# A change to a kernel

A Trainium2 kernel in raw Bass. Each change is traced through the code before it is run; then its result is given, and at the end why.

## The inputs

From the reference program:

~~~python
kernel_name = 'mk_prb_d2_jaxref_r8_19a2d9'
~~~

The reference program's inputs, by name, type and shape:

~~~text
L0_attn_x: float32 [8, 512, 128]
L0_attn_w_in: float32 [384, 128]
L0_attn_b_in: float32 [384]
L0_attn_w_out: float32 [128, 128]
L0_attn_b_out: float32 [128]
L0_ffn_weight_q: int8 [128, 128]
L0_ffn_weight_scale: float32 [128]
L0_ffn_bias: float32 [128]
L1_attn_Wk: float32 [128, 128]
L1_attn_bk: float32 [128]
L1_attn_Wq: float32 [128, 128]
L1_attn_bq: float32 [128]
L1_attn_Wv: float32 [128, 128]
L1_attn_bv: float32 [128]
L1_ffn_norm_scale: float32 [128]
L1_ffn_w_router: float32 [8, 128]
L1_ffn_w_up: float32 [8, 512, 128]
L1_ffn_w_down: float32 [8, 128, 256]
~~~

## The kernel

This version passes the check below. Parts that the changes do not touch are left out, as marked.

~~~python
from contextlib import ExitStack
import concourse.bass as bass
from concourse import mybir
F32 = mybir.dt.float32
BF16 = mybir.dt.bfloat16
I32 = mybir.dt.int32
U32 = mybir.dt.uint32
ALU = mybir.AluOpType
ACT = mybir.ActivationFunctionType
AX = mybir.AxisListType
P = 128
NB = 8
T = 512
NT = T // P
H = 16
HD = P // H
NA = H // 2
HP = P // 2
NS = T // HP
HG = 4
# ... lines 21 to 24 left out
MAGIC = 12582912.0
# ... lines 26 to 30 left out
MROW = NTERM * HD
HROW = MROW + 2
NA_BANKS = 3
RING = 3
# ... lines 35 to 43 left out
def layer0(nc, ctx, x, w_inT, b_in, bv, w_outT, b_out, wqT, wscale, fbias, x1_dram, buf, later):
    parts_dram = nc.dram_tensor("parts_dram", [NB, 2, 2, NTERM, HP, T], BF16).ap()
    base_dram = nc.dram_tensor("base_dram", [NB, P, NT, P], F32).ap()
    def sb(name, shape, dt=F32):
        return ctx.enter_context(nc.sbuf_tensor(name, shape, dt))
# ... lines 49 to 62 left out
    ident = buf["ident"]
# ... lines 64 to 101 left out
    A = [ctx.enter_context(nc.psum_tensor(f"A{i}", [P, 512], F32)) for i in range(NA_BANKS)]
    SB = [ctx.enter_context(nc.psum_tensor(f"SB{i}", [P, 512], F32)) for i in range(NB_BANKS)]
    PV = ctx.enter_context(nc.psum_tensor("PV", [P, 512], F32))
    misc = ctx.enter_context(nc.psum_tensor("misc", [P, 512], F32))
# ... lines 106 to 118 left out
     pe_xnT, pe_q, pe_k, pe_xqT, pe_ffn, pe_v, pe_A, pe_B, pe_PV, pe_mT, pe_ctx, pe_ctxT, pe_out, pe_bv) = (
# ... lines 120 to 246 left out
    def _(pool):
# ... lines 248 to 255 left out
        for half in range(2):
# ... lines 257 to 259 left out
            pool.affine_select(out=near, in_=near, compare_op=ALU.is_ge, fill=NEG, base=0,
                               pattern=[[1, HP]], channel_multiplier=-1).then_inc(pool_const, 1)
            pool.affine_select(out=far, in_=far, compare_op=ALU.is_ge, fill=NEG, base=0,
                               pattern=[[-1, HP]], channel_multiplier=1).then_inc(pool_const, 1)
        pool.wait_ge(pool_const, 10)
        def rstd_of(g):
            pool.wait_ge(dve_ag, NT * (g + 1))
            pool.tensor_scalar(veps[:], mv[:, :, 1], 1e-5, None, ALU.add).then_inc(pool_ve, 1)
            pool.wait_ge(pool_ve, g + 1)
            pool.tensor_tensor(rstd[:], veps[:], mhalf[:], ALU.pow).then_inc(pool_rs, 1)
        def norm(g):
            pool.wait_ge(pool_rs, g + 1)
            pool.wait_ge(pe_xnT, g)
# ... lines 273 to 275 left out
            for i in range(NT):
                pool.tensor_scalar(xn[:, i, :], xb[:, i, :], mv[:, i, 0:1], rstd[:, i:i + 1],
                                   ALU.subtract, ALU.mult).then_inc(pool_xn, 1)
        def base_x(g):
# ... lines 280 to 282 left out
            pool.tensor_tensor(base0[:], xb[:], xn[:], ALU.add).then_inc(pool_b0, 1)
# ... lines 284 to 290 left out
        def quant_clip(g):
# ... lines 292 to 294 left out
            pool.tensor_scalar(t2[:], t1[:], MAGIC - 128, MAGIC + 127, ALU.max, ALU.min).then_inc(pool_t2, 1)
        def quant_int(g):
# ... lines 297 to 299 left out
            pool.tensor_scalar(xq[:], t2[:], MAGIC, None, ALU.subtract).then_inc(pool_xq, 1)
# ... lines 301 to 306 left out
        def base_ffn(g):
# ... lines 308 to 311 left out
            pool.tensor_tensor(base2[:], base1[:], ffn[:], ALU.add).then_inc(pool_b2, 1)
        def rest(g, which):
# ... lines 314 to 317 left out
            pool.tensor_tensor(out[:], full[:], tile[:, 0, :], ALU.subtract).then_inc(done, 1)
# ... lines 319 to 322 left out
        def third(g, which):
            tile, r, need, done = ((qp, rq, pool_q2, pool_q3), (kp, rk, pool_k2, pool_k3))[which]
            pool.wait_ge(need, g + 1 - which)
            pool.tensor_tensor(tile[:, 2, :], r[:], tile[:, 1, :], ALU.subtract).then_inc(done, 1)
# ... lines 327 to 335 left out
        pool.wait_ge(dve_const, 5)
# ... lines 337 to 364 left out
        pool.affine_select(out=buf["tri"][:], in_=buf["tri"][:], compare_op=ALU.is_gt, fill=0.0, base=0,
                           pattern=[[1, P]], channel_multiplier=-1).then_inc(pool_later, 1)
    @block.scalar
    def _(act):
# ... lines 369 to 371 left out
        def evac_xnT(g):
            act.wait_ge(pe_xnT, g + 1)
            act.activation(xnT[g % 2][:], misc[:], ACT.Copy).then_inc(act_xnT, 1)
        def evac_q(g):
            act.wait_ge(pe_q, g + 1)
# ... lines 377 to 385 left out
        def evac_k(g):
            act.wait_ge(pe_k, g + 1)
# ... lines 388 to 416 left out
        def evac_v(g, odd, par):
            act.wait_ge(pe_v, g + 1)
            if g < 2:
                act.wait_ge(dve_const, 10)
            else:
                act.wait_ge(pe_PV, STEPS * NS * (g - 1))
            vals = v_bank(g)[:].rearrange("p (i b a d) -> p i b a d", i=NT, b=2, a=NA)
            tiles = Va[g % 2][:].rearrange("p (i o) a w -> p i o a w", o=2)
            rows = slice(HP * odd, HP * odd + HP)
            out = tiles[HP * par:HP * par + HP, :, odd, :, 2 * HD * par:2 * HD * par + HD]
            act.activation(out, vals[rows, :, par], ACT.Copy).then_inc(act_v, 1)
# ... lines 428 to 433 left out
        act.wait_ge(pool_const, 6)
# ... lines 435 to 480 left out
    def _(dve):
# ... lines 482 to 488 left out
        def norm(g):
            dve.wait_ge(pool_rs, g + 1)
            if g > 0:
                dve.wait_ge(pe_xnT, g)
# ... lines 493 to 495 left out
            for i in range(NT):
                nc.vector.tensor_scalar(xn[:, i, :], xb[:, i, :], mv[:, i, 0:1], rstd[:, i:i + 1],
                                        ALU.subtract, ALU.mult).then_inc(dve_xn, 1)
        def first_k():
            dve.wait_ge(pe_k, 1)
            nc.vector.tensor_scalar(kf[:], SB[1][:], b_col[:, 1:2], None, ALU.add).then_inc(dve_k, 1)
            nc.vector.tensor_scalar(kp[:, 0, :], SB[1][:], b_col[:, 1:2], None, ALU.add).then_inc(dve_k, 1)
            dve.wait_ge(dve_k, 2)
            nc.vector.tensor_tensor(rk[:], kf[:], kp[:, 0, :], ALU.subtract).then_inc(dve_k, 1)
# ... lines 505 to 507 left out
            nc.vector.tensor_tensor(kp[:, 2, :], rk[:], kp[:, 1, :], ALU.subtract).then_inc(dve_k, 1)
        def absmax(g):
            dve.wait_ge(*normed(g))
            nc.vector.tensor_reduce(amax[:], xn[:], AX.X, ALU.max, apply_absolute_value=True).then_inc(dve_amax, 1)
        def scales(g):
# ... lines 513 to 515 left out
            nc.vector.tensor_scalar(xscale[:], amax[:], 1e-6, 1.0 / 127.0, ALU.max, ALU.mult).then_inc(dve_xs, 1)
            dve.wait_ge(dve_xs, g + 1)
            nc.vector.reciprocal(xrec[:], xscale[:]).then_inc(dve_xr, 1)
        def ffn_out(g, i):
# ... lines 520 to 524 left out
            nc.vector.scalar_tensor_tensor(ffn[:, i, :], ffn_bank(g)[:, i * P:(i + 1) * P], xscale[:, i:i + 1],
                                           ws_row[:], ALU.mult, ALU.mult).then_inc(dve_ffn, 1)
# ... lines 527 to 535 left out
        def max_parts(step):
# ... lines 537 to 541 left out
            nc.vector.tensor_reduce(upper, mneg[:, par, :].unsqueeze(2), AX.X, ALU.max).then_inc(dve_mp, 1)
            dve.wait_ge(dve_mp, 2 * step + 1)
            nc.vector.tensor_tensor(lower, mneg[:, par, :], upper, ALU.subtract).then_inc(dve_mp, 1)
        def context(g, half, bank):
# ... lines 546 to 552 left out
            nc.vector.tensor_tensor(ctxn[:, 2 * half:2 * half + 2, :].rearrange("p q (h d) -> p (q h) d", d=HD),
                                    v[:, :, 0:HD], rec[:, half, :].unsqueeze(2).to_broadcast([P, 2 * H, HD]),
                                    ALU.mult).then_inc(dve_ctx, 1)
        def out_x1(g):
            dve.wait_ge(pe_out, g + 1)
# ... lines 558 to 560 left out
            nc.vector.tensor_tensor(x1s[:].rearrange("p i d -> p (i d)"), misc[:],
                                    base_r[:].rearrange("p i d -> p (i d)"), ALU.add).then_inc(dve_x1, 1)
        def fill(i):
            nc.vector.memset(Ks[i][:].bitcast(F32), ONE_PAIR).then_inc(dve_fill, 1)
        nc.vector.memset(Va[0][:], 0.0).then_inc(dve_const, 1)
# ... lines 566 to 568 left out
        dve.wait_ge(pool_const, 10)
        nc.vector.tensor_copy(ends16[:, 0, :], band[:, 0:HP]).then_inc(dve_const, 1)
        nc.vector.tensor_copy(ends16[:, 1, :], band[:, 4 * HP:5 * HP]).then_inc(dve_const, 1)
# ... lines 572 to 575 left out
        nc.vector.tensor_copy(wq[:], wq8[:].bitcast(mybir.dt.int8)).then_inc(dve_const, 1)
        nc.vector.tensor_copy(bv_wide[:], bv_col[:].to_broadcast([P, P])).then_inc(dve_bv, 1)
        nc.vector.tensor_tensor(fb_row[:], bo_row[:], fb_row[:], ALU.add).then_inc(dve_bv, 1)
# ... lines 579 to 584 left out
        nc.vector.tensor_tensor(bsum_row[:], A[1][:, 0:P], fb_row[:], ALU.add).then_inc(dve_const, 1)
        ag(1)
        nc.vector.memset(Va[1][:], 0.0).then_inc(dve_const, 1)
        dve.wait_ge(dve_const, 6)
        for par in range(2):
            rows, col = slice(HP * par, HP * par + HP), 2 * HD * par + HD
            for i in range(2):
                nc.vector.memset(Va[i][rows, :, :, col:col + 1], 1.0).then_inc(dve_const, 1)
# ... lines 593 to 636 left out
    def _(pe):
        def turn_xn(g, before):
            pe.wait_ge(*normed(g))
            pe.wait_ge(*before)
            for i in range(NT):
                mm = nc.tensor.transpose(misc[:, i * P:(i + 1) * P], xn[:, i, :], ident[:])
            mm.then_inc(pe_xnT, 1)
        def project(g, which, done, before):
            pe.wait_ge(act_xnT, g + 1)
            pe.wait_ge(*before)
# ... lines 647 to 649 left out
        def values(g, before):
            pe.wait_ge(act_xnT, g + 1)
            pe.wait_ge(*before)
            for i in range(NT):
                mm = nc.tensor.matmul(v_bank(g)[:, i * P:(i + 1) * P], xnT[g % 2][:, i * P:(i + 1) * P],
                                      w_in[:, 2 * P:3 * P], start=True, stop=True)
            mm.then_inc(pe_v, 1)
        def turn_xq(g, before):
            pe.wait_ge(pool_xq, g + 1)
            pe.wait_ge(*before)
            out = SB[0][:, 0:256].bitcast(BF16) if g == 0 else misc16
            for i in range(NT):
                mm = nc.tensor.transpose(out[:, i * P:(i + 1) * P], xq[:, i, :], ident16[:])
            mm.then_inc(pe_xqT, 1)
        def ffn_mm(g, before):
            pe.wait_ge(act_xqT, g + 1)
            pe.wait_ge(*before)
            for i in range(NT):
                mm = nc.tensor.matmul(ffn_bank(g)[:, i * P:(i + 1) * P], xqT[:, i * P:(i + 1) * P], wq[:],
                                      start=True, stop=True)
            mm.then_inc(pe_ffn, 1)
        def piece(step, n):
# ... lines 672 to 679 left out
            for r0 in (0, HP):
                rows = slice(r0, r0 + MROW)
                out = HP - r0
                mm = nc.tensor.matmul(A[k % NA_BANKS][out:out + HP, 0:w], Qs[b % RING][rows, a, HP * sub:HP * sub + HP],
                                      Ks[b % RING][rows, a, lo:lo + w], start=True, stop=True,
                                      tile_position=(r0, out))
            mm.then_inc(pe_A, 1)
        def turn_max(step, before):
            pe.wait_ge(dve_mp, 2 * (step + 1))
            pe.wait_ge(*before)
            nc.tensor.transpose(misc16[0:2 * UNITS, 0:P], mp[:, step % 2, :], ident16[:]).then_inc(pe_mT, 1)
        def scores(b, u):
# ... lines 692 to 699 left out
            if k == 0:
# ... lines 701 to 703 left out
                pe.wait_ge(dve_const, 10)
            out = SB[k % NB_BANKS]
            for r0 in (0, HP):
                rows = slice(r0, r0 + HROW)
                nc.tensor.matmul(out[r0:r0 + HP, 0:w], Ks[b % RING][rows, a, HP * sub:HP * sub + HP],
                                 Qs[b % RING][rows, a, lo:lo + w], start=True, stop=True)
            for r0 in (0, HP):
                rows = slice(r0, r0 + HP)
# ... lines 712 to 716 left out
                mm = nc.tensor.matmul(ends, ident16[rows, rows], masks, start=False, stop=True, skip_group_check=True)
            mm.then_inc(pe_B, 1)
        def attend(step, sub):
# ... lines 720 to 727 left out
            for c in range(HG):
                mm = nc.tensor.matmul(PV[32 * c:32 * c + 32, lo:lo + w], Va[b % 2][:, sub, HG * hg + c, :],
                                      Pb[:, group % 4, c, 0:w], start=sub == 0, stop=True, skip_group_check=True,
                                      tile_position=(0, 32 * c))
            mm.then_inc(pe_PV, 1)
        def turn_ctx(g, half, bank, before):
            pe.wait_ge(act_pv, STEPS * (g + 1))
            pe.wait_ge(*before)
            for q in range(2):
                for hg in range(STEPS):
                    k, qb = 2 * q + hg, 2 * half + q
                    mm = nc.tensor.transpose(bank[:, k * P:(k + 1) * P], cs[:, hg, qb * P:(qb + 1) * P], ident[:])
            mm.then_inc(pe_ctx, 1)
        def turn_ctxn(g, before):
            pe.wait_ge(dve_ctx, 2 * (g + 1))
            pe.wait_ge(*before)
            for qb in range(NT):
                mm = nc.tensor.transpose(misc[:, qb * P:(qb + 1) * P], ctxn[:, qb, :], ident[:])
            mm.then_inc(pe_ctxT, 1)
        def out_mm(g):
            pe.wait_ge(act_ctxT, g + 1)
            for i in range(NT):
                mm = nc.tensor.matmul(misc[:, i * P:(i + 1) * P], ctxT[:, i * P:(i + 1) * P], w_out[:],
                                      start=True, stop=True)
            mm.then_inc(pe_out, 1)
        pe.wait_ge(pool_const, 6)
# ... lines 754 to 757 left out
        project(0, 0, pe_q, (act_xnT, 1))
        project(0, 1, pe_k, (act_xnT, 1))
# ... lines 760 to 766 left out
        project(1, 0, pe_q, (act_xnT, 2))
        project(1, 1, pe_k, (act_xnT, 2))
        pe.wait_ge(dve_const, 6)
# ... lines 770 to 780 left out
        for b in range(NB):
            g = b + 2
            for u in range(SLOTS):
# ... lines 784 to 802 left out
                if g < NB:
                    if u == 25:
                        turn_xn(g, (act_mT, STEPS * b + 2))
                    if u == 29:
                        project(g, 0, pe_q, (act_xnT, g + 1))
                    if u == 33:
                        project(g, 1, pe_k, (act_q1, g + 1))
# ... lines 810 to 821 left out
        out_mm(NB - 1)
NE = 8
HID = 256
TOPK = 2
# ... lines 826 to 831 stand in the diff
    def sb(name, shape, dt=F32):
        return ctx.enter_context(nc.sbuf_tensor("l1_" + name, shape, dt))
    buf = {n: sb(n, [P, P]) for n in ("wq", "wk", "bvr")}
    buf["wvr"] = sb("wvr", [P, P + NE])
    buf.update({n: sb(n, [P, 1]) for n in ("bqc", "bkc", "nsc")})
    buf["wr"] = sb("wr", [P, NE])
    buf["ident"] = sb("ident", [P, P])
    buf["tri"] = sb("tri", [P, P], BF16)
    buf["ones"] = sb("ones", [P, P], BF16)
# ... lines 841 to 843 left out
    buf["x1_stored"] = ctx.enter_context(nc.semaphore("x1_stored"))
    return buf
def layer1(nc, ctx, x1, buf, xs, x2b, tab, w_up, w_dn, w_up_in, w_dn_in, banks, after):
    def sb(name, shape, dt=F32):
        return ctx.enter_context(nc.sbuf_tensor(name, shape, dt))
# ... lines 849 to 852 left out
    ident, tri, ones, mhalf, xall = (buf[n] for n in ("ident", "tri", "ones", "mhalf", "xall"))
    bqs = sb("l1_bqs", [P, 1])
    iota8i = sb("iota8i", [P, NE], I32)
    iota8 = sb("iota8", [P, NE])
# ... lines 857 to 867 stand in the diff
    arg = sb("l1_arg", [P, 2, NT])
    inv = [sb(f"l1_inv{i}", [P, 2, NT]) for i in range(2)]
    mhalves = sb("l1_mhalves", [P, 2, NT])
    xn = [sb(f"l1_xn{i}", [P, NT, P]) for i in range(3)]
# ... lines 872 to 894 left out
    S = [sb(f"S{i}", [P, NE], BF16) for i in range(2)]
    msum = sb("msum", [P, NE])
    Re = sb("Re", [P, NT, NE])
    prod = sb("prod", [P, NT, TOPK, NE])
    posf = sb("posf", [P, NT, TOPK])
    pos = [sb(f"pos{i}", [P, NT, TOPK], U32) for i in range(2)]
    pay = [sb(f"pay{i}", [P, TOPK, NT, ROW]) for i in range(2)]
# ... lines 902 to 925 stand in the diff
    act_arg0, act_arg1 = s["arg0"], s["arg1"]
    act_pay1, act_pay2, act_up, act_sq, act_xnT, act_q, act_k, act_exp, act_em, act_bqs = (
# ... lines 928 to 937 stand in the diff
    ISC = float(P) ** -0.5
    block = ctx.enter_context(nc.Block())
    @block.sync
    def _(sp):
# ... lines 942 to 945 left out
        sp.wait_ge(dve_const, 2)
        sp.dma_start(xs[NE * CAP:NE * CAP + P, :], padrow[:]).then_inc(dma_pad_hw, 16)
# ... lines 948 to 952 left out
        sp.wait_ge(dve_fin, 3)
        for e in range(NE):
            row = sp.value_load(padi[0:1, e:e + 1], min_val=0, max_val=NE * CAP - P)
            sp.dma_start(xs[bass.ds(row, P), :], padrow[:]).then_inc(dma_pads, 16)
        sp.wait_ge(dma_pads, 16 * NE)
        sp.wait_ge(dve_fin, FIN)
        for rows in dma_rows:
            sp.wait_ge(rows, 16 * TOPK * NT * NB // 2)
        after["sp"](sp)
    @block.gpsimd
    def _(pool):
        def root_0():
            pool.wait_ge(dve_ag, NT)
            pool.tensor_scalar(arg[:, 0, :], mv[:, :, 1], 1e-5, None, ALU.add).then_inc(pool_ve, 1)
# ... lines 967 to 980 left out
        root_0()
        pool.memset(eps[:, 0:1], 1e-5).then_inc(pool_const, 1)
        pool.memset(eps[:, 1:2], 1e-6).then_inc(pool_const, 1)
# ... lines 984 to 991 stand in the diff
            if g + 1 < NB:
                roots(g + 1, (g + 1) % 2)
            scatter(g, g % 2)
        after["pool"](pool)
    @block.scalar
    def _(act):
# ... lines 998 to 1010 left out
        def evac_xnT(g):
            act.wait_ge(pe_xnT, g + 1)
            act.activation(xnT[:], XV, ACT.Copy).then_inc(act_xnT, 1)
        def evac_q(g, pg):
            act.wait_ge(pe_q, g + 1)
            act.activation(qT[pg][:], QK[:], ACT.Identity, bias=bqs[:, 0:1], scale=ISC).then_inc(act_q, 1)
        def evac_k(g, pg):
            act.wait_ge(pe_k, g + 1)
            act.activation(kT[pg][:], QK[:], ACT.Identity, bias=bkc[:, 0:1]).then_inc(act_k, 1)
# ... lines 1020 to 1023 left out
        def rows_of(g, pg, before):
            act.wait_ge(dma_rows[pg], 16 * TOPK * NT * before)
# ... lines 1026 to 1037 left out
        act.wait_ge(pool_const, NCP)
# ... lines 1039 to 1046 left out
        for g in range(NB):
# ... lines 1048 to 1052 left out
            for kt in range(NT):
                act.wait_ge(dve_max, NT * g + kt + 1)
                act.wait_ge(pe_out, g)
# ... lines 1056 to 1071 left out
    def _(dve):
# ... lines 1073 to 1083 left out
        def norm_of(g):
# ... lines 1085 to 1087 left out
            for i in range(NT):
                nc.vector.tensor_scalar(xn[g % 3][:, i, :], xall[:, g, i, :], mv[:, i, 0:1],
                                        inv[1 - g % 2][:, 0, i:i + 1], ALU.subtract, ALU.mult).then_inc(dve_xn, 1)
        def evac_v(g, pg):
            dve.wait_ge(pe_v, g + 1)
            nc.vector.tensor_tensor(v[pg][:].rearrange("p (b i) d -> p b i d", b=2), blocks[:, :, :, 0:P],
                                    bvr[:].unsqueeze(1).unsqueeze(1).to_broadcast([P, 2, 2, P]), ALU.add)\
                .then_inc(dve_v, 1)
        def route_a(g, pg):
            done = [RA * g]
            def step(ins, wait=True):
                ins.then_inc(dve_ra, 1)
                done[0] = done[0] + 1
                if wait:
                    dve.wait_ge(dve_ra, done[0])
            dve.wait_ge(pe_v, g + 1)
            dve.wait_ge(act_em, g)
            dve.wait_ge(pool_inv, g + 2)
            step(nc.vector.tensor_tensor(sc[:].rearrange("p (b i) e -> p b i e", b=2), blocks[:, :, :, P:P + NE],
                                         inv[pg][:, 1, :].rearrange("p (b i) -> p b i", b=2).unsqueeze(3)
                                         .to_broadcast([P, 2, 2, NE]), ALU.mult))
# ... lines 1109 to 1113 left out
            step(nc.vector.tensor_tensor(oh[pg][:], iota8[:].unsqueeze(1).unsqueeze(1).to_broadcast([P, NT, TOPK, NE]),
                                         ixf[:, :, 0:TOPK].unsqueeze(3).to_broadcast([P, NT, TOPK, NE]), ALU.is_equal))
            step(nc.vector.tensor_tensor(M[pg][:], oh[pg][:, :, 0, :], oh[pg][:, :, 1, :], ALU.add), False)
            step(nc.vector.tensor_tensor(dm[:], mx[:, :, 1], mx[:, :, 0], ALU.subtract))
        def ranks(g, last):
            dve.wait_ge(pe_rank, g + 1)
            if last:
                dve.wait_ge(pe_cnt, 1)
            if not (isinstance(g, int) and g == 0):
                dve.wait_ge(dve_rb, RB * g)
            nc.vector.tensor_tensor(Re[:], RT[:, 0:NT * NE].rearrange("p (i e) -> p i e", e=NE),
                                    ebase[:].unsqueeze(1).to_broadcast([P, NT, NE]), ALU.add).then_inc(dve_rb, 1)
        def route_b(g, p):
            done = [RB * g]
            def step(ins, wait=True):
                ins.then_inc(dve_rb, 1)
                done[0] = done[0] + 1
                if wait:
                    dve.wait_ge(dve_rb, done[0])
# ... lines 1133 to 1135 left out
            step(nc.vector.tensor_tensor(prod[:], oh[p][:], Re[:].unsqueeze(2).to_broadcast([P, NT, TOPK, NE]),
                                         ALU.mult))
            step(nc.vector.tensor_reduce(posf[:], prod[:], AX.X, ALU.add))
            step(nc.vector.tensor_copy(pos[p][:], posf[:]), False)
            step(nc.vector.tensor_reduce(msum[:], M[p][:].rearrange("p i e -> p e i"), AX.X, ALU.add))
            step(nc.vector.tensor_tensor(S[1 - p][:], S[p][:], msum[:], ALU.add), False)
            step(nc.vector.tensor_scalar(dest[:], dest[:], float(TOPK * NT), None, ALU.add))
            dve.wait_ge(act_em, g + 1)
            step(nc.vector.tensor_scalar(den[:], em[:], 1.0, None, ALU.add))
            step(nc.vector.tensor_copy(
                pay[p][:, :, :, P + 1].bitcast(I32).rearrange("p k i -> p i k"),
                dest[:].rearrange("p (i k) -> p i k", k=TOPK)))
            step(nc.vector.reciprocal(pay[p][:, 0, :, P], den[:]))
            step(nc.vector.tensor_tensor(pay[p][:, 1, :, P], em[:], pay[p][:, 0, :, P], ALU.mult), False)
        stat(0)
        nc.vector.memset(padrow[:], 0.0).then_inc(dve_const, 1)
        dve.wait_ge(dve_const, 1)
        nc.vector.memset(padrow[:, P + 1:P + 2].bitcast(I32), TOKENS * TOPK).then_inc(dve_const, 1)
        nc.vector.tensor_scalar(wvr[:, P:P + NE], wr[:], nsc[:, 0:1], None, ALU.mult).then_inc(dve_const, 1)
        norm_of(0)
        stat(1)
        dve.wait_ge(pool_const, NCP)
# ... lines 1158 to 1173 stand in the diff
            fin[0] += 1
            if wait:
# ... lines 1176 to 1202 stand in the diff
                ranks(g, last)
                rows_to_pad()
                route_b(g, p)
            for kt in range(NT):
                dve.wait_ge(pe_S, NT * g + kt + 1)
                dve.wait_ge(act_exp, NT * g)
                nc.vector.tensor_reduce(mneg[:, kt:kt + 1], Sb[kt][:], AX.X, ALU.max, negate=True)\
# ... lines 1210 to 1215 stand in the diff
                dve.wait_ge(act_exp, NT * g + kt + 1)
                dve.wait_ge(pe_out, g)
                nc.vector.reciprocal(srec[:, kt:kt + 1], ssum[:, kt:kt + 1]).then_inc(dve_rec, 1)
                dve.wait_ge(dve_rec, NT * g + kt + 1)
                dve.wait_ge(dve_v, g + 1)
                nc.vector.tensor_scalar(vs[:, kt, :], v[p][:, kt, :], srec[:, kt:kt + 1], ISC, ALU.mult, ALU.mult)\
# ... lines 1222 to 1226 left out
                evac_v(g + 1, o)
                if g + 2 < NB:
                    norm_of(g + 2)
                route_a(g + 1, o)
# ... lines 1231 to 1236 stand in the diff
        def turn(g):
            pe.wait_ge(dve_xn, NT * (g + 1))
            pe.wait_ge(dve_v, g)
            if not (isinstance(g, int) and g == 0):
                pe.wait_ge(dve_ra, RA * (g - 1) + 1)
            for i in range(NT):
                mm = nc.tensor.transpose(XV[:, i * P:(i + 1) * P], xn[g % 3][:, i, :], ident[:])
            mm.then_inc(pe_xnT, 1)
        def rank(g, p, last):
# ... lines 1246 to 1248 left out
            out = RT[:, 0:NT * NE]
            nc.tensor.matmul(out, tri[:], M[p][:].rearrange("p i e -> p (i e)"), start=True, stop=True)
            for j in range(NT - 1):
                nc.tensor.matmul(out[:, (j + 1) * NE:], ones[:], M[p][:, j, :].unsqueeze(1)
                                 .to_broadcast([P, NT - 1 - j, NE]), start=False, stop=True,
                                 skip_group_check=True)
# ... lines 1255 to 1262 stand in the diff
        def q(g):
            pe.wait_ge(act_xnT, g + 1)
            pe.wait_ge(act_k, g)
            nc.tensor.matmul(QK[:], wq[:], xnT[:], start=True, stop=True).then_inc(pe_q, 1)
        def k(g):
            pe.wait_ge(act_q, g + 1)
            nc.tensor.matmul(QK[:], wk[:], xnT[:], start=True, stop=True).then_inc(pe_k, 1)
        def values(g):
            if not (isinstance(g, int) and g == 0):
                pe.wait_ge(dve_rb, RB * (g - 1) + 1)
            for i in range(NT):
                mm = nc.tensor.matmul(blocks[:, i // 2, i % 2, :], xnT[:, i * P:(i + 1) * P], wvr[:],
                                      start=True, stop=True)
            mm.then_inc(pe_v, 1)
        turn(0)
        q(0)
        pe.wait_ge(dve_const, 3)
        values(0)
        k(0)
        for g in range(NB):
# ... lines 1283 to 1287 left out
            pe.wait_ge(act_k, g + 1)
            pe.wait_ge(act_exp, NT * g)
            for kt in range(NT):
                nc.tensor.matmul(Sb[kt][:], kT[p][:, kt * P:(kt + 1) * P], qT[p][:], start=True, stop=True)\
                    .then_inc(pe_S, 1)
# ... lines 1293 to 1298 left out
            pe.wait_ge(dve_vs, NT * (g + 1))
            pe.wait_ge(dve_out, g)
            for i in range(NT):
                for kt in range(NT):
# ... lines 1303 to 1312 stand in the diff
            nc.tensor.matmul(XR[:, 512:512 + P], ident[:], ident[:], start=True, stop=True)
        pe.wait_ge(dve_out, NB)
        after["pe"](pe)
def experts(nc, ctx, xs, yk, x2b, xall, w_up, w_dn, tab, ident, out, banks):
    def sb(name, shape, dt=F32):
        return ctx.enter_context(nc.sbuf_tensor(name, shape, dt))
# ... lines 1319 to 1327 left out
    yb = sb("yb", [P, NB, NT, TOPK, P])
    Sb, XR, QK, OU = banks
    XT, UP, HT, DN = (QK, OU), Sb[0:2], (XR[:, 0:512], XR[:, 512:1024]), Sb[2:4]
    act_table, act_xT, act_silu, act_y, dve_h, dve_hT, dve_res, pe_xT, pe_up, pe_hT, pe_dn = (
        sem("ex_" + n) for n in "table xT silu yo h hT res pxT pup phT pdn".split())
    dma_t = [sem(f"ex_t{i}") for i in range(R)]
    dma_y = [sem(f"ex_y{i}") for i in range(R)]
# ... lines 1335 to 1356 stand in the diff
            pool.wait_ge(act_y, t + 1)
            pool.indirect_dma_start(
                out=yk[:, :], out_offset=bass.IndirectOffsetOnAxis(ap=xt[r][:, P + 1:P + 2].bitcast(U32), axis=0),
                in_=y[r][:], in_offset=None, bounds_check=TOKENS * TOPK - 1, oob_is_err=False)\
                .then_inc(dma_y[r], 16)
    def act_part(act):
# ... lines 1363 to 1370 left out
        act.activation(sg[0][:, 0:1], ident[:, 0:1], ACT.Silu).then_inc(act_table, 1)
        act.wait_ge(act_table, 1)
        evac_xT(0)
        for t in range(NTILES):
            if t + 1 < NTILES:
                evac_xT(t + 1)
            act.wait_ge(pe_up, t + 1)
            if t >= 2:
                act.wait_ge(dve_h, t - 1)
            act.activation(sg[t % 2][:], UP[t % 2][:, HID:2 * HID], ACT.Silu).then_inc(act_silu, 1)
            if t >= 2:
# ... lines 1382 to 1391 stand in the diff
            dve.wait_ge(pe_hT, t + 1)
            nc.vector.tensor_copy(hT[t % 2][:], HT[t % 2][:, 0:HID]).then_inc(dve_hT, 1)
# ... lines 1394 to 1399 stand in the diff
            dve.wait_ge(act_silu, t + 1)
            nc.vector.scalar_tensor_tensor(h[t % 2][:], sg[t % 2][:], xt[t % R][:, P:P + 1], UP[t % 2][:, 0:HID],
# ... lines 1402 to 1415 stand in the diff
            pe.wait_ge(dma_t[r], 16 * (t // R + 1))
            nc.tensor.transpose(XT[t % 2][:, 0:P], xt[r][:, 0:P], ident[:]).then_inc(pe_xT, 1)
        def turn_h(t):
# ... lines 1419 to 1421 left out
            for j in range(2):
                mm = nc.tensor.transpose(HT[t % 2][:, j * P:(j + 1) * P], h[t % 2][:, j * P:(j + 1) * P], ident[:])
            mm.then_inc(pe_hT, 1)
        def down(t, e):
# ... lines 1426 to 1428 left out
            for j in range(2):
                mm = nc.tensor.matmul(DN[t % 2][:, 0:P], hT[t % 2][:, j * P:(j + 1) * P],
                                      w_dn[:, bass.ds(e * 2 + j, 1), :].rearrange("p a d -> p (a d)"),
                                      start=j == 0, stop=j == 1)
            mm.then_inc(pe_dn, 1)
        def expert_of(t):
            return pe.value_load(tab[0:1, 1, t:t + 1], min_val=0, max_val=NE - 1)
        turn(0)
        expert = {0: expert_of(0)}
        for t in range(NTILES):
# ... lines 1439 to 1444 left out
            if t + 1 < NTILES:
# ... lines 1446 to 1451 left out
        turn_h(NTILES - 1)
        for t in (NTILES - 2, NTILES - 1):
            down(t, expert[t])
    return {"sp": sp_part, "pool": pool_part, "act": act_part, "dve": dve_part, "pe": pe_part}
def build(nc, x, w_inT, b_in, bv0, w_outT, b_out, wqT, wscale, fbias, WqT, bq, WkT, bk, WvT, bv, nscale, wrT,
          w_up_in, w_dn_in, out):
    x1 = nc.dram_tensor("x1_dram", [NB, T, P], F32).ap()
    xs = nc.dram_tensor("expert_rows", [NE * CAP + P, ROW], F32).ap()
    yk = nc.dram_tensor("results", [TOKENS * TOPK, P], F32).ap()
    with ExitStack() as outer:
        def sb(name, shape, dt=F32):
            return outer.enter_context(nc.sbuf_tensor(name, shape, dt))
# ... lines 1464 to 1471 left out
        x2b = sb("x2b", [P, NB * NT, P])
        tab = sb("tab", [1, 2, NTILES], I32)
        w_up = sb("w_up", [P, NE, 2 * HID])
        w_dn = sb("w_dn", [P, NE * 2, P])
        with ExitStack() as ctx:
            banks = ([ctx.enter_context(nc.psum_tensor(f"l1_S{i}", [P, 512], F32)) for i in range(NT)],
                     ctx.enter_context(nc.psum_tensor("l1_XR", [P, 1024], F32)),
                     ctx.enter_context(nc.psum_tensor("l1_QK", [P, 512], F32)),
                     ctx.enter_context(nc.psum_tensor("l1_OU", [P, 512], F32)))
            after = experts(nc, ctx, xs, yk, x2b, buf["xall"], w_up, w_dn, tab, buf["ident"], out, banks)
            layer1(nc, ctx, x1, buf, xs, x2b, tab, w_up, w_dn, w_up_in, w_dn_in, banks, after)
# ... lines 1483 to 1488 left out
def kernel(**inputs):
# ... lines 1490 to 1510 left out
    return r.results[0]["out"]
~~~

## The check

Each version is built for the chip and then run in the instruction-level simulator with its race detector on. The run must end, and the outputs must be finite and agree with the reference within bounds. A version can fail by a data race, a semaphore race, a deadlock, NaN or inf, wrong values, a read of memory that it has not written, or a refusal by the build. The simulator fills memory that was never written with NaN and refuses most reads of bytes that still belong to an earlier tile.

## Change 1, to the kernel above

~~~diff
--- before.py
+++ after.py
@@ -826,6 +826,7 @@
 TOKENS = NB * T
 ROW = P + 2
 CAP = TOKENS + P
+NCELL = NB * NE
 NTILES = (TOKENS * TOPK + NE * (P - 1)) // P
 WARM_X = 20
 def layer1_inputs(nc, ctx):
@@ -857,11 +858,11 @@
     ebase = sb("ebase", [P, NE])
     dest_i = sb("dest_i", [P, NT * TOPK], I32)
     dest = sb("dest", [P, NT * TOPK])
-    tile_i = sb("tile_i", [1, NTILES], I32)
-    tile_f = sb("tile_f", [1, NTILES])
-    nine_i = sb("nine_i", [1, NE + 1], I32)
-    nine_f = sb("nine_f", [1, NE + 1])
-    upto = sb("upto", [1, NE, NE])
+    tile_i = sb("tile_i", [P, 1], I32)
+    tile_f = sb("tile_f", [P, 1])
+    tile_row = sb("tile_row", [P, 1])
+    upto = sb("upto", [P, NE, NE])
+    estep = sb("estep", [P, NCELL])
     padrow = sb("padrow", [P, ROW])
     stats = sb("l1_stats", [P, NT, 6])
     mv = sb("l1_mv", [P, NT, 2])
@@ -902,24 +903,26 @@
     cnt = sb("cnt", [P, NE])
     padp = sb("padp", [1, NE])
     padi = sb("padi", [1, NE], I32)
-    nt_a = sb("nt_a", [P, NE])
-    nt_f = sb("nt_f", [P, NE])
-    cprod = sb("cprod", [1, NE, NE])
-    cum = sb("cum", [1, NE])
-    vals = sb("vals", [1, NE + 1])
-    cx = sb("cx", [1, NE])
-    le = sb("le", [1, NTILES, NE])
-    et = sb("et", [1, NTILES])
-    oh9 = sb("oh9", [1, NTILES, NE + 1])
-    pv9 = sb("pv9", [1, NTILES, NE + 1])
-    bt = sb("bt", [1, NTILES])
-    bt2 = sb("bt2", [1, NTILES])
+    nt_a = sb("nt_a", [P, NCELL])
+    nt_f = sb("nt_f", [P, NB + 1, NE])
+    more = sb("more", [P, NB, NE])
+    cprod = sb("cprod", [P, NB, NE, NE])
+    cwithin = sb("cwithin", [P, NB, NE])
+    cbefore = sb("cbefore", [P, NB])
+    cum = sb("cum", [P, NB, NE])
+    back = sb("back", [P, NB, NE])
+    base = sb("base", [P, NCELL + 1])
+    bstep = sb("bstep", [P, NCELL])
+    le = sb("le", [P, NCELL])
+    steps = sb("steps", [P, 2, NCELL])
+    sums = sb("sums", [P, 2])
     Sb, XR, QK, OU = banks
     XV, RT = XR[:, 0:512], XR[:, 512 + 2 * (P + NE):1024]
+    CNT = 64
     blocks = XR[:].rearrange("p (b w) -> p b w", b=2)[:, :, 0:2 * (P + NE)].rearrange("p b (i w) -> p b i w", i=2)
     names = """x pad_hw const cdve ve inv pay1 pay2 up sq arg0 arg1 xnT qT kT exp em bqs
         bn ag xn max v rec vs out ra rb fin
-        p_xnT p_q p_k p_v p_rank p_S p_out p_cnt sc_dma pad_dma""".split()
+        p_xnT p_q p_k p_v p_rank p_S p_out p_cnt p_cols sc_dma pad_dma""".split()
     s = {n: sem("l1s_" + n) for n in names}
     dma_x, dma_pad_hw, dma_up, dma_dn = s["x"], s["pad_hw"], sem("l1s_w_up"), sem("l1s_w_dn")
     pool_const, pool_ve, pool_inv = (s[n] for n in "const ve inv".split())
@@ -928,10 +931,11 @@
         s[n] for n in "pay1 pay2 up sq xnT qT kT exp em bqs".split())
     dve_const, dve_bn, dve_ag, dve_xn, dve_max, dve_v, dve_rec, dve_vs, dve_out, dve_ra, dve_rb, dve_fin = (
         s[n] for n in "cdve bn ag xn max v rec vs out ra rb fin".split())
-    pe_xnT, pe_q, pe_k, pe_v, pe_rank, pe_S, pe_out, pe_cnt = (
-        s[n] for n in "p_xnT p_q p_k p_v p_rank p_S p_out p_cnt".split())
+    pe_xnT, pe_q, pe_k, pe_v, pe_rank, pe_S, pe_out, pe_cnt, pe_cols = (
+        s[n] for n in "p_xnT p_q p_k p_v p_rank p_S p_out p_cnt p_cols".split())
     dma_rows, dma_pads = [sem(f"l1s_rows{i}") for i in range(2)], s["pad_dma"]
-    NCP = 7
+    NCP = 6
+    COLS = 17
     FIN = 18
     RA = 13
     RB = 11
@@ -984,8 +988,7 @@
         pool.memset(mhalves[:], -0.5).then_inc(pool_const, 1)
         pool.iota(iota8i[:], [[1, NE]], base=0, channel_multiplier=0).then_inc(pool_const, 1)
         pool.iota(dest_i[:], [[1, NT * TOPK]], base=0, channel_multiplier=NB * NT * TOPK).then_inc(pool_const, 1)
-        pool.iota(tile_i[:], [[1, NTILES]], base=0, channel_multiplier=0).then_inc(pool_const, 1)
-        pool.iota(nine_i[:], [[1, NE + 1]], base=0, channel_multiplier=0).then_inc(pool_const, 1)
+        pool.iota(tile_i[:], [[1, 1]], base=0, channel_multiplier=1).then_inc(pool_const, 1)
         pool.wait_ge(pool_const, NCP)
         roots(0, 0)
         for g in range(NB):
@@ -1158,16 +1161,25 @@
         nc.vector.tensor_copy(iota8[:], iota8i[:]).then_inc(dve_const, 1)
         nc.vector.tensor_scalar(ebase[:], iota8i[:], float(CAP), None, ALU.mult).then_inc(dve_const, 1)
         nc.vector.tensor_scalar(dest[:], dest_i[:], -float(TOPK * NT), None, ALU.add).then_inc(dve_const, 1)
-        nc.vector.tensor_copy(tile_f[:], tile_i[:]).then_inc(dve_const, 1)
-        nc.vector.tensor_copy(nine_f[:], nine_i[:]).then_inc(dve_const, 1)
         nc.vector.memset(S[0][:], 0.0).then_inc(dve_const, 1)
-        dve.wait_ge(dve_const, 9)
-        nc.vector.tensor_tensor(upto[:], iota8[0:1, :].unsqueeze(1).to_broadcast([1, NE, NE]),
-                                iota8[0:1, :].unsqueeze(2).to_broadcast([1, NE, NE]), ALU.is_le).then_inc(dve_const, 1)
         evac_v(0, 0)
         norm_of(1)
-        dve.wait_ge(dve_const, 10)
+        dve.wait_ge(dve_const, 7)
         route_a(0, 0)
+        def order_constants():
+            nc.vector.tensor_copy(tile_f[:], tile_i[:]).then_inc(dve_const, 1)
+            nc.vector.tensor_scalar(tile_row[:], tile_i[:], float(P), None, ALU.mult).then_inc(dve_const, 1)
+            nc.vector.tensor_tensor(upto[:], iota8[:].unsqueeze(1).to_broadcast([P, NE, NE]),
+                                    iota8[:].unsqueeze(2).to_broadcast([P, NE, NE]), ALU.is_le).then_inc(dve_const, 1)
+            nc.vector.memset(nt_f[:, 0, :], 0.0).then_inc(dve_const, 1)
+            nc.vector.memset(base[:, NCELL:NCELL + 1], float(NE * CAP)).then_inc(dve_const, 1)
+            last_of = estep[:].rearrange("p (b e) -> p b e", e=NE)[:, :, NE - 1:NE]
+            nc.vector.memset(estep[:], 1.0).then_inc(dve_const, 1)
+            dve.wait_ge(dve_const, 13)
+            nc.vector.memset(last_of, 1.0 - NE).then_inc(dve_const, 1)
+            dve.wait_ge(dve_const, 14)
+            nc.vector.memset(estep[:, NCELL - 1:NCELL], 0.0).then_inc(dve_const, 1)
+            dve.wait_ge(dve_const, 15)
         fin = [0]
         def step(ins, wait=True):
             ins.then_inc(dve_fin, 1)
@@ -1176,27 +1188,33 @@
                 dve.wait_ge(dve_fin, fin[0])
         def rows_to_pad():
             dve.wait_ge(pe_cnt, 1)
-            step(nc.vector.tensor_copy(cnt[:], RT[:, 64:64 + NE]))
+            step(nc.vector.tensor_copy(cnt[:], RT[:, CNT + NCELL - NE:CNT + NCELL]))
             step(nc.vector.tensor_tensor(padp[:], cnt[0:1, :], ebase[0:1, :], ALU.add))
             step(nc.vector.tensor_copy(padi[:], padp[:]), False)
         def tables():
-            step(nc.vector.tensor_scalar(nt_a[:], cnt[:], 1.0 / P, (P - 1) / P - (P - 1) / (2 * P), ALU.mult, ALU.add))
-            step(nc.vector.tensor_scalar(nt_f[:], nt_a[:], MAGIC, MAGIC, ALU.add, ALU.subtract))
-            step(nc.vector.tensor_tensor(cprod[:], upto[:], nt_f[0:1, :].unsqueeze(1).to_broadcast([1, NE, NE]), ALU.mult))
-            step(nc.vector.tensor_reduce(cum[:], cprod[:], AX.X, ALU.add))
-            step(nc.vector.tensor_tensor(cx[:], cum[:], nt_f[0:1, :], ALU.subtract))
-            step(nc.vector.scalar_tensor_tensor(vals[:, 0:NE], cx[:], -float(P), ebase[0:1, :], ALU.mult, ALU.add), False)
-            step(nc.vector.memset(vals[:, NE:NE + 1], float(NE * CAP)))
-            step(nc.vector.tensor_tensor(le[:], cum[:].unsqueeze(1).to_broadcast([1, NTILES, NE]),
-                                         tile_f[:].unsqueeze(2).to_broadcast([1, NTILES, NE]), ALU.is_le))
-            step(nc.vector.tensor_reduce(et[:], le[:], AX.X, ALU.add))
-            step(nc.vector.tensor_tensor(oh9[:], nine_f[:].unsqueeze(1).to_broadcast([1, NTILES, NE + 1]),
-                                         et[:].unsqueeze(2).to_broadcast([1, NTILES, NE + 1]), ALU.is_equal))
-            step(nc.vector.tensor_tensor(pv9[:], oh9[:], vals[:].unsqueeze(1).to_broadcast([1, NTILES, NE + 1]), ALU.mult))
-            step(nc.vector.tensor_reduce(bt[:], pv9[:], AX.X, ALU.add))
-            step(nc.vector.scalar_tensor_tensor(bt2[:], tile_f[:], float(P), bt[:], ALU.mult, ALU.add))
-            step(nc.vector.tensor_scalar(tab[:, 0, :], bt2[:], float(NE * CAP), None, ALU.min), False)
-            step(nc.vector.tensor_scalar(tab[:, 1, :], et[:], float(NE - 1), None, ALU.min))
+            step(nc.vector.tensor_scalar(nt_a[:], RT[:, CNT:CNT + NCELL], 1.0 / P, (P - 1) / P - (P - 1) / (2 * P),
+                                         ALU.mult, ALU.add))
+            step(nc.vector.tensor_scalar(nt_f[:, 1:NB + 1, :].rearrange("p b e -> p (b e)"), nt_a[:], MAGIC, MAGIC,
+                                         ALU.add, ALU.subtract))
+            now, before = nt_f[:, 1:NB + 1, :], nt_f[:, 0:NB, :]
+            step(nc.vector.tensor_tensor(more[:], now, before, ALU.subtract))
+            step(nc.vector.tensor_tensor(cprod[:], upto[:].unsqueeze(1).to_broadcast([P, NB, NE, NE]),
+                                         more[:].unsqueeze(2).to_broadcast([P, NB, NE, NE]), ALU.mult))
+            step(nc.vector.tensor_reduce(cwithin[:], cprod[:], AX.X, ALU.add), False)
+            step(nc.vector.tensor_reduce(cbefore[:], before, AX.X, ALU.add))
+            step(nc.vector.tensor_tensor(cum[:], cwithin[:], cbefore[:].unsqueeze(2).to_broadcast([P, NB, NE]), ALU.add))
+            step(nc.vector.tensor_tensor(back[:], now, cum[:], ALU.subtract))
+            step(nc.vector.scalar_tensor_tensor(base[:, 0:NCELL].rearrange("p (b e) -> p b e", e=NE), back[:], float(P),
+                                                ebase[:].unsqueeze(1).to_broadcast([P, NB, NE]), ALU.mult, ALU.add))
+            step(nc.vector.tensor_tensor(bstep[:], base[:, 1:NCELL + 1], base[:, 0:NCELL], ALU.subtract), False)
+            step(nc.vector.tensor_scalar(le[:], cum[:].rearrange("p b e -> p (b e)"), tile_f[:, 0:1], None, ALU.is_le))
+            step(nc.vector.tensor_tensor(steps[:, 0, :], le[:], bstep[:], ALU.mult), False)
+            step(nc.vector.tensor_tensor(steps[:, 1, :], le[:], estep[:], ALU.mult))
+            step(nc.vector.tensor_reduce(sums[:], steps[:], AX.X, ALU.add))
+            step(nc.vector.tensor_scalar(sums[:, 0:1], sums[:, 0:1], tile_row[:, 0:1], float(NE * CAP), ALU.add, ALU.min))
+        def rows_of_tiles():
+            dve.wait_ge(pe_cols, 1)
+            step(nc.vector.tensor_copy(tab[:], QK[0:1, 0:2 * P].rearrange("p (c t) -> p c t", t=P)[:, :, 0:NTILES]))
         for g in range(NB):
             p, o, last = g % 2, 1 - g % 2, g == NB - 1
             if last:
@@ -1210,6 +1228,8 @@
                     .then_inc(dve_max, 1)
             if not last:
                 ranks(g, last)
+            if g == NB - 2:
+                order_constants()
             if g + 2 < NB:
                 stat(g + 2)
             for kt in range(NT):
@@ -1231,6 +1251,7 @@
             dve.wait_ge(pe_out, g + 1)
             nc.vector.tensor_tensor(x2b[:, g * NT:(g + 1) * NT, :], OU[:].rearrange("p (i d) -> p i d", i=NT),
                                     xn[g % 3][:], ALU.add).then_inc(dve_out, 1)
+        rows_of_tiles()
         after["dve"](dve)
     @block.tensor
     def _(pe):
@@ -1255,8 +1276,11 @@
             mm = nc.tensor.matmul(out, ones[:], S[p][:].unsqueeze(1).to_broadcast([P, NT, NE]), start=False, stop=True,
                                   skip_group_check=True)
             mm.then_inc(pe_rank, 1)
+            if g > 0:
+                c = CNT + NE * (g - 1)
+                nc.tensor.matmul(RT[:, c:c + NE], ones[:], S[p][:], start=True, stop=True)
             if last:
-                out = RT[:, 64:64 + NE]
+                out = RT[:, CNT + NE * g:CNT + NE * g + NE]
                 for j in range(NT):
                     nc.tensor.matmul(out, ones[:], M[p][:, j, :], start=j == 0, stop=False)
                 nc.tensor.matmul(out, ones[:], S[p][:], start=False, stop=True).then_inc(pe_cnt, 1)
@@ -1303,10 +1327,14 @@
                     mm = nc.tensor.matmul(OU[:, i * P:(i + 1) * P], pr[:, kt, i * P:(i + 1) * P], vs[:, kt, :],
                                           start=kt == 0, stop=kt == NT - 1)
             mm.then_inc(pe_out, 1)
+        pe.wait_ge(dve_fin, COLS)
+        pe.wait_ge(act_k, NB)
+        for c in range(2):
+            mm = nc.tensor.transpose(QK[0:1, c * P:(c + 1) * P], sums[:, c:c + 1], ident[:])
+        mm.then_inc(pe_cols, 1)
         pe.wait_ge(dve_fin, FIN)
         pe.wait_ge(act_up, NB)
         pe.wait_ge(act_exp, NT * NB)
-        pe.wait_ge(act_k, NB)
         pe.wait_ge(dve_rb, RB * NB)
         pe.wait_ge(dma_dn, 16)
         for i in range(WARM_X):
@@ -1335,22 +1363,34 @@
     dma_yb = [sem(f"cb_load{b}") for b in range(NB)]
     dve_sum, dve_done, stored = (sem("cb_" + n) for n in ("sum", "done", "stored"))
     FIRST_RES = 8
+    READY = NE * 2 + 6
+    SUM_AT = READY
+    SENT_AT = READY + 8
     def turns(r):
         return (NTILES - r - 1) // R + 1
+    ov = out.rearrange("b (p i) d -> b p (i d)", i=NT)
+    def store(engine, b):
+        engine.wait_ge(dve_done, b + 1)
+        engine.dma_start(ov[b], x2b[:, b * NT:(b + 1) * NT, :].rearrange("p i d -> p (i d)")).then_inc(stored, 16)
     def sp_part(sp):
         def load(t):
             r = t % R
             row = sp.value_load(tab[0:1, 0, t:t + 1], min_val=0, max_val=NE * CAP)
             sp.dma_start(xt[r][:], xs[bass.ds(row, P), :]).then_inc(dma_t[r], 16)
+        yv = yk.rearrange("(p b i k) d -> b p (i k d)", p=P, b=NB, i=NT)
+        def results(b):
+            sp.dma_start(yb[:, b].rearrange("p i k d -> p (i k d)"), yv[b]).then_inc(dma_yb[b], 16)
         for t in range(NTILES):
             if t >= R:
                 sp.wait_ge(dma_y[t % R], 16 * (t // R))
             load(t)
-        yv = yk.rearrange("(p b i k) d -> b p (i k d)", p=P, b=NB, i=NT)
+            if t >= READY and (t - READY) % NE == 0:
+                results((t - READY) // NE)
+            if t >= SENT_AT and (t - SENT_AT) % NE == 0:
+                store(sp, (t - SENT_AT) // NE)
         for r in range(R):
             sp.wait_ge(dma_y[r], 16 * turns(r))
-        for b in range(NB):
-            sp.dma_start(yb[:, b].rearrange("p i k d -> p (i k d)"), yv[b]).then_inc(dma_yb[b], 16)
+        results(NB - 1)
     def pool_part(pool):
         for t in range(NTILES):
             r = t % R
@@ -1382,10 +1422,8 @@
                 evac_y(t - 2)
         for t in (NTILES - 2, NTILES - 1):
             evac_y(t)
-        ov = out.rearrange("b (p i) d -> b p (i d)", i=NT)
-        for b in range(NB):
-            act.wait_ge(dve_done, b + 1)
-            act.dma_start(ov[b], x2b[:, b * NT:(b + 1) * NT, :].rearrange("p i d -> p (i d)")).then_inc(stored, 16)
+        for b in range(NB - 2, NB):
+            store(act, b)
         act.wait_ge(stored, 16 * NB)
     def dve_part(dve):
         def turned(t):
@@ -1394,6 +1432,14 @@
         def residual(b):
             rows = x2b[:, b * NT:(b + 1) * NT, :]
             nc.vector.tensor_tensor(rows, rows, xall[:, b], ALU.add).then_inc(dve_res, 1)
+        def both(b):
+            dve.wait_ge(dma_yb[b], 16)
+            nc.vector.tensor_tensor(yb[:, b, :, 0, :], yb[:, b, :, 0, :], yb[:, b, :, 1, :], ALU.add).then_inc(dve_sum, 1)
+        def total(b):
+            rows = x2b[:, b * NT:(b + 1) * NT, :]
+            dve.wait_ge(dve_sum, b + 1)
+            dve.wait_ge(dve_res, b + 1)
+            nc.vector.tensor_tensor(rows, yb[:, b, :, 0, :], rows, ALU.add).then_inc(dve_done, 1)
         for t in range(NTILES):
             if t >= 1:
                 turned(t - 1)
@@ -1402,14 +1448,15 @@
                                            ALU.mult, ALU.mult).then_inc(dve_h, 1)
             if FIRST_RES <= t < FIRST_RES + NB:
                 residual(t - FIRST_RES)
+            if t >= SUM_AT and t < SUM_AT + NE * (NB - 2):
+                if (t - SUM_AT) % NE == 0:
+                    both((t - SUM_AT) // NE)
+                if (t - SUM_AT) % NE == 1:
+                    total((t - SUM_AT) // NE)
         turned(NTILES - 1)
-        dve.wait_ge(dve_res, NB)
-        for b in range(NB):
-            dve.wait_ge(dma_yb[b], 16)
-            rows = x2b[:, b * NT:(b + 1) * NT, :]
-            nc.vector.tensor_tensor(yb[:, b, :, 0, :], yb[:, b, :, 0, :], yb[:, b, :, 1, :], ALU.add).then_inc(dve_sum, 1)
-            dve.wait_ge(dve_sum, b + 1)
-            nc.vector.tensor_tensor(rows, yb[:, b, :, 0, :], rows, ALU.add).then_inc(dve_done, 1)
+        for b in range(NB - 2, NB):
+            both(b)
+            total(b)
     def pe_part(pe):
         def turn(t):
             r = t % R
~~~

### Trace

1. The diff in order.
 - `NCELL = NB * NE` = 64.
 - `tile_i`, `tile_f` become [P, 1]. `tile_row` and `estep` [P, 64] are added and `upto` becomes [P, 8, 8]; `nine_i` and `nine_f` go.
 - Table scratch is replaced: `nt_f` [P, 9, 8], `more`, `cprod`, `cum`, `back`, `base` [P, 65], `bstep`, `le`, `steps`, `sums` [P, 2].
 - `CNT = 64`, semaphore `pe_cols`, `NCP = 6`, `COLS = 17`; `FIN = 18` is unchanged.
 - Pool loses one iota. DVE constants move into `order_constants`.
 - `rows_to_pad` reads other RT columns, `tables` is rewritten, and `rows_of_tiles` copies QK to `tab`.
 - PE: a count matmul per g > 0 in RT, two transposes of `sums` into QK, and the `act_k` wait moved up.
 - experts: `results`, `store`, `both` and `total` are interleaved into the tile loops.

2. Constants. Before: padrow memsets 1 and 2, `wvr` 3, then `iota8` 4, `ebase` 5, `dest` 6, `S[0]` 7. `dve.wait_ge(dve_const, 7)` matches. `order_constants` adds `tile_f` 8, `tile_row` 9, `upto` 10, `nt_f` 11, `base` 12, `estep` 13, then `last_of` 14 and the final memset 15. The waits 13, 14, 15 match, and each overlapping memset has its wait. Pool has one iota fewer and NCP falls from 7 to 6. These close.

3. Count columns. RT = XR[:, 784:1024], 240 wide. At g = 1, c = 64; at g = 4, c = 88; at g = 7, c = 112, and the last group uses 120:128. `S[p]` at g holds the batches before g, because `S[1 - p]` is formed as `S[p]` plus `msum`. Column block g-1 is therefore cumulative through batch g-1. Rank output is RT[:, 0:32], so no bytes overlap. `start=True` clears bits over the bank, not data (the Trainium skill's PSUM page), and the rank group has ended by then. Values are sound.

4. Does the count matmul meet a DVE read in its bank? `mm.then_inc(pe_rank, 1)` stands before `nc.tensor.matmul(RT[:, c:c + NE], ones[:], S[p][:], start=True, stop=True)`, which has no increment. DVE in `ranks` waits `pe_rank` at g + 1 and reads RT[:, 0:32], in the same 2 KiB bank (XR columns 512 to 1023). Only for the last g is `pe_cnt` awaited. The PSUM page makes a TensorE write against a VectorE read of one bank and quadrant a collision even at disjoint columns. For g = 1 to 6 DVE has waited for `pe_S` up to 4(g+1) before `ranks`. If PE issues `rank` before the score matmuls, that covers the count matmul; if after, nothing does. The call lies in omitted lines, so this remains possible, not certain.

5. Table arithmetic. `nt_a` = n/128 + 127/256, rounded with MAGIC: n = 1 gives 0.504 and rounds to 1, n = 128 gives 1.496 and rounds to 1. This is a ceiling. `more` is the new tiles per cell, `cwithin` the prefix in the batch, `cbefore` the tiles of earlier batches. base[0] = 128 * (now - cum) + 0 = 0, so the sum of `le * bstep` telescopes to the right base. A tile past the end reaches 8 * 4224 and is clipped by `ALU.min`. `estep` is 1 seven times then -7, with the last one 0, so its sum gives the expert, and 7 past the end. Values are right.

6. Count of `dve_fin`. `step` increments whether or not it waits. `rows_to_pad`: `cnt` 1, `padp` 2, `padi` 3, matching `sp.wait_ge(dve_fin, 3)`. `tables`:
 - `nt_a` 4, `nt_f` 5, `more` 6, `cprod` 7
 - `cwithin` 8, `cbefore` 9, `cum` 10, `back` 11
 - `base` 12, `bstep` 13, `le` 14
 - `steps[:, 0]` 15, `steps[:, 1]` 16
 - reduce into `sums` 17
 - `tensor_scalar(sums[:, 0:1], ...)` 18
 `rows_of_tiles` is 19. As a check on the method, the old `tables` had fifteen steps, and 3 + 15 = 18 was the old FIN. The new one also has fifteen, plus the copy.

7. What does `COLS = 17` cover? PE does `pe.wait_ge(dve_fin, COLS)` and then `nc.tensor.transpose(QK[0:1, c * P:(c + 1) * P], sums[:, c:c + 1], ident[:])`. Value 17 is the reduce. The write that adds `tile_row` into `sums[:, 0:1]` is increment 18. DVE passes its own wait for 17 and writes the column while PE may be reading it for c = 0. Could another wait cover it? `act_k` at NB concerns the last K evacuation. The g = 7 wait for `dve_vs` at 32 would cover it only if `tables()` ran before the last `vs` instruction; its call is in omitted lines.

8. What does `FIN = 18` cover? `tab` is now written only by increment 19, in `rows_of_tiles`, after `dve.wait_ge(pe_cols, 1)`. SP does `sp.wait_ge(dve_fin, FIN)`, then the `dma_rows` waits, then `after["sp"](sp)`, whose first load is `sp.value_load(tab[0:1, 0, t:t + 1], ...)`. The row scatters do not depend on the `tab` copy, so no printed wait orders that copy before the read. PE likewise waits FIN and `dve_out` at NB, but the copy is issued after the eighth `dve_out` increment, so neither covers `tab[0:1, 1, t:t + 1]`. Nothing printed on SP or PE awaits 19. This is a write and two reads of `tab` left unordered, wherever `tables()` is called. If a read wins, `tab` is unwritten there.

9. New QK operand. ACT's last QK read is awaited by `act_k` at NB before the transposes. [128, 1] by a 128 identity gives [1, 128] at partition 0, in one bank. DVE reads after `pe_cols`. The next QK writer is the PE transpose into XT[0]; its only printed link to DVE's QK read would be `dve_fin` at 19, which FIN does not reach. The input row wait `dma_t` comes from SP, itself not ordered after the copy. The same missing count also leaves this QK pair unordered.

10. Expert interleaving. NTILES = 9208 // 128 = 71. Tiles touching batches up to b end by index 8b + 14. `results(b)` is issued at t = 22 + 8b, after SP has waited for tile t - R. R is omitted; R up to 8 suffices. b = 0 goes at 22, b = 3 at 46, b = 6 at 70, and 7 follows the final waits. DVE `both(b)` at the same t waits `dma_yb[b]`; `total(b)` is at 23 + 8b; SP stores at 30 + 8b for b = 0 to 5, and ACT stores 6 and 7. `residual` runs at t = 8 to 15, before any total. SP's store waits for work seven tiles earlier on DVE, so no cycle shows. Eight stores meet `16 * NB`.

11. Weighing. Certain from the printed lines: `FIN` stops one increment short, so SP and PE read `tab` with nothing ordering them after the DVE copy. `COLS` one short very probably gives an earlier race on `sums[:, 0:1]`, and the count matmul may give a bank conflict from g = 1. All three are the same class. The remaining uncertainty is whether the simulator instead reports an unwritten `tab` read first. The forecast is a data race, at latest on `tab`.

Verdict before the run: it fails with a data race (chance of passing: 4 in 100).

### Result

The version failed with a data race.

~~~text
PsumBankConflict: PSUM bank conflict (core 0): DVE READ(l1_XR) and the earlier PE WRITE(l1_XR) both use PSUM bank 5, partitions 0-31, and nothing orders them: the earlier instruction is PE instruction #3992 and engine DVE is only synchronized with PE instructions through #3991.
Prior Instruction I-13121 :  PE Matmult out=[dt.float32@l1_XR_set+848:[[1024, 128], [1, 8]]] in=[dt.bfloat16@S1_set:[[8, 128], [1, 8]], dt.bfloat16@l1_ones_set:[[128, 128], [1, 128]]] start_tensor_calc=True stop_tensor_calc=True tile_size=(128, 128) tile_position=(0, 0) 
Current Instruction I-11999 : DVE TensorTensor wait:S[l1s_rb]>=11 out=[dt.float32@Re_set:[[32, 128], [1, 32]]] in=[dt.float32@l1_XR_set+784:[[1024, 128], [1, 32]], dt.float32@ebase_set:[[8, 128], [0, 4], [1, 8]]] op=AluOpType.add  update:S[l1s_rb]++1
~~~

## Trying a fix

Step 4 found this: PE #3992 writes column 848 = 784 + `CNT`, the g = 1 count from `S1`, after `pe_rank` fired on #3991; DVE reads column 784 in bank 5. `pe_rank` must follow it. Steps 7, 8 and 9 need `COLS` 18 and `FIN` 19.

~~~diff
--- before.py
+++ after.py
@@ -936,6 +936,6 @@
     dma_rows, dma_pads = [sem(f"l1s_rows{i}") for i in range(2)], s["pad_dma"]
     NCP = 6
-    COLS = 17
-    FIN = 18
+    COLS = 18
+    FIN = 19
     RA = 13
     RB = 11
@@ -1276,8 +1276,8 @@
             mm = nc.tensor.matmul(out, ones[:], S[p][:].unsqueeze(1).to_broadcast([P, NT, NE]), start=False, stop=True,
                                   skip_group_check=True)
-            mm.then_inc(pe_rank, 1)
             if g > 0:
                 c = CNT + NE * (g - 1)
-                nc.tensor.matmul(RT[:, c:c + NE], ones[:], S[p][:], start=True, stop=True)
+                mm = nc.tensor.matmul(RT[:, c:c + NE], ones[:], S[p][:], start=True, stop=True)
+            mm.then_inc(pe_rank, 1)
             if last:
                 out = RT[:, CNT + NE * g:CNT + NE * g + NE]
~~~

`ranks` now waits for the count matmul, and `pe_rank` still rises once per group. `COLS` covers the last write of `sums`; `FIN` covers the `tab` copy, which PE permits through `pe_cols` before it waits for 19, so no cycle shows. The remaining risk is a hidden fault in the interleaved `results` and `store`: the left-out `R` must be at most 8, and scatters to other `yk` rows are still in flight then. Chance of passing: 72 in 100.

The patched version passed the check.

The pass confirms that the reported pair is now ordered; the patched version was not run on a chip. The patch cures that fault and keeps the change's design, but `ranks` now also waits for the count matmul. The two constants follow the recount, but no run tested them alone. The order of `results` behind the scatters rests on `R`, which stands in a left-out line.

## Why change 1 failed

What decides, by the message and the Trainium skill's PSUM page, is bank and quadrant, not columns. Before the change the increment sat on the group's last RT write, and `pe_cnt` covered the last group's extra counts. The TensorE page says matmuls complete in program order, so one increment covers both writes. On a chip an overlap would raise `PSUM_COLLISION` and could return wrong data, depending on timing (not run).

The trace in hindsight. Step 4 found the reported pair but left it possible, because the calls of `rank` stand in omitted lines; the message settles that `pe_S` did not cover it at g = 1. The verdict rested instead on step 8, the short `FIN`, a second fault by the recount that the failing run did not reach. Steps 6 and 8 hold: `sums[:, 0:1]` is finished at 18 and `tab` at 19, and the patched version waits for both. Whether `dve_vs` would have covered step 7's read hangs on an omitted call and stays open. Step 10 took R up to 8 as enough; the patched version's pass raises no objection.

To carry over. When a PE instruction is added after the one that carries a semaphore increment, check whether it writes the PSUM bank and quadrant that the waiter then reads or writes, even at other columns. When a step is added to a counted chain, recount the constants that its waiters use.
